# A change to a kernel

A Trainium2 kernel in raw Bass. Each change is traced through the code before it is run; then its result is given, and at the end why.

## The inputs

From the reference program:

~~~python
kernel_name = 'mk_xattn_ffn_d1_seqx_r2_d0a17a'
~~~

The reference program's inputs, by name, type and shape:

~~~text
x: float32 [4, 1024, 1024]
ctx_2048: float32 [4, 1024, 1024]
mask_Bx1xS2_ff0: float32 [4, 1, 1024]
L0_ffn_router_w: float32 [32, 1024]
L0_ffn_e_bias: float32 [32]
L0_ffn_W_gate: float32 [32, 1024, 512]
L0_ffn_W_up: float32 [32, 1024, 512]
L0_ffn_W_down: float32 [32, 512, 1024]
L0_ffn_shared_gate: float32 [1024, 1024]
L0_ffn_shared_up: float32 [1024, 1024]
L0_ffn_shared_down: float32 [1024, 1024]
~~~

## The kernel

This version passes the check below. Parts that the changes do not touch are left out, as marked.

~~~python
from contextlib import ExitStack
import numpy as np
import concourse.bass as bass
from concourse import mybir
ALU = mybir.AluOpType
ACT = mybir.ActivationFunctionType
AX = mybir.AxisListType
F32 = mybir.dt.float32
F16 = mybir.dt.float16
BF16 = mybir.dt.bfloat16
I32 = mybir.dt.int32
U32 = mybir.dt.uint32
P = 128
# ... lines 14 to 21 left out
X_SCALE = 2.0 ** 10
# ... lines 23 to 28 left out
def moe_kernel(nc, x, ctx_in, mask, router_t, e_bias, w_gate, w_up, w_down, sh_gate, sh_up, sh_down, out,
               xn_dram, slot_dram):
    T, D = x.shape
    E = router_t.shape[1]
    SI = sh_gate.shape[1]
    I = SI // 2
    TOPK, NGRP, TOPG = 4, 8, 3
    EPG = E // NGRP
    C = -(-(5 * T) // (4 * E))
    HC = C // 2
    TC = C - P
    TQ = P // TC
    TD = D // TQ
    G = 256
    NT = G // P
    GROUPS = T // G
    KD = D // P
    KS = SI // P
    KI = I // P
    BATCH_TILES = 8
    HALF = 512
    CH = 4
    XCHUNKS = T // (CH * P)
    CCHUNKS = XCHUNKS - 2
    COLS = 2 * E
    with ExitStack() as stack:
        def sb(name, shape, dt):
            return stack.enter_context(nc.sbuf_tensor(name, shape, dt))
        def sem(name):
            return stack.enter_context(nc.semaphore(name))
        W = sb("W", [P, 49152], F16)
        BIG = sb("BIG", [P, 24576], BF16)
        X = sb("X", [P, 2 * NT * D], F32)
        FR = sb("FR", [P, 4096], F32)
        XT = sb("XT", [P, 2 * KD * G], F16)
# ... lines 64 to 85 left out
        sc1 = sb("sc1", [P, 16], F32)
# ... lines 87 to 116 left out
        tab = sb("tab", [P, E, 2, 2], F32)
        tok = sb("tok", [P, E], F32)
        quarter = sb("quarter", [P, 1], F32)
        gidx = sb("gidx", [P, COLS], U32)
# ... lines 121 to 125 left out
        PS = [stack.enter_context(nc.psum_tensor(f"ps{i}", [P, 512], F32)) for i in range(8)]
        def wview(at, k, n):
            return W[:, at:at + k * n].rearrange("p (k n) -> p k n", k=k)
        SW = [[wview((2 * m + v) * 8192, 8, 1024) for v in range(2)] for m in range(3)]
        EW = [[[wview(b * 24576 + (2 * m + v) * 4096, KI if m == 2 else KD, D if m == 2 else I) for v in range(2)]
# ... lines 131 to 137 stand in the diff
        lift_x = XT[:, :].bitcast(F32)
        lift_ctx = [HH[:, :].bitcast(F32), W[:, 24576:28672].bitcast(F32)]
        ew_stage = [BIG[:, 4096 * m:4096 * (m + 1)].bitcast(F32) for m in range(6)]
        xbuf = [X[:, b * NT * D:(b + 1) * NT * D].rearrange("p (t d) -> p t d", t=NT) for b in range(2)]
        xn = [FR[:, j * D:(j + 1) * D] for j in range(NT)]
        xqT = FR[:, 2048:3072].bitcast(BF16).rearrange("p (k t) -> p k t", k=KD)
# ... lines 144 to 146 left out
        xT = [XT[:, v * KD * G:(v + 1) * KD * G].rearrange("p (k t) -> p k t", k=KD) for v in range(2)]
# ... lines 148 to 164 left out
        xn_quarters = xn_dram.rearrange("t (c d) -> (t c) d", c=TQ)
        peak_row = lg[0:1, 0:P]
        peak_in = [PS[n][0:1, 0:P] for n in range(2)]
        peak_out = [PS[n][:, P:P + 1] for n in range(2)]
        logit_ps = PS[2][:, 0:G]
        score_ps = PS[3][:, 0:NT * E]
        pos_ps = PS[5][:, 0:NT * E].rearrange("p (t e) -> p t e", t=NT)
        ld_small = sem("ld_small")
# ... lines 173 to 182 stand in the diff
        st_xn = [sem(f"st_xn{j}") for j in range(NT)]
        st_out = [sem(f"st_out{b}") for b in range(2)]
        st_slot = sem("st_slot")
        st_y = [sem(f"st_y{b}") for b in range(2)]
        consts_ready = sem("consts_ready")
        pool_step = sem("pool_step")
        x_sum, x_mean, x_square, x_norm, p1_done = map(sem, ("x_sum", "x_mean", "x_square", "x_norm", "p1_done"))
        a_lift = sem("a_lift")
        amax_ready, x_root, peak_across, peak_spread, peak_back, scales_ready = map(
            sem, ("amax_ready", "x_root", "peak_across", "peak_spread", "peak_back", "scales_ready"))
        sw_hi, sw_lo, rw_hi, rw_lo = map(sem, ("sw_hi", "sw_lo", "rw_hi", "rw_lo"))
        pe_gu, pe_xq, pe_xa, pe_xt, pe_dn, pe_lg, pe_lt, pe_pos = map(
            sem, ("pe_gu", "pe_xq", "pe_xa", "pe_xt", "pe_dn", "pe_lg", "pe_lt", "pe_pos"))
        a_v, a_cv, a_xq, a_xn, a_xh, a_sig, a_hh, a_lg, a_sc = map(
            sem, ("a_v", "a_cv", "a_xq", "a_xn", "a_xh", "a_sig", "a_hh", "a_lg", "a_sc"))
        d_pos = sem("d_pos")
        d_q, d_cq, d_x2, d_var, d_nb, d_xl, d_t, d_h, d_hl, d_out, d_picks, d_route, d_chain = map(
            sem, ("d_q", "d_cq", "d_x2", "d_var", "d_nb", "d_xl", "d_t", "d_h", "d_hl", "d_out", "d_picks",
                  "d_route", "d_chain"))
        a_hi, d_lo, t_xq, t_xn = map(sem, ("a_hi", "d_lo", "t_xq", "t_xn"))
        p_xm, p_rs, p_carry = map(sem, ("p_xm", "p_rs", "p_carry"))
        x_gu, x_xt, x_dn, x_hi, x_lo, x_sig, x_hh, x_xh, x_y, x_t, x_h, x_hl, x_xl = map(
            sem, ("x_gu", "x_xt", "x_dn", "x_hi", "x_lo", "x_sig", "x_hh", "x_xh", "x_y", "x_t", "x_h",
                  "x_hl", "x_xl"))
        def wait(eng, s, value):
            if isinstance(value, int) and value <= 0:
                return
            eng.wait_ge(s, value)
# ... lines 211 to 214 left out
        class Chain:
            def __init__(self, eng, s):
                self.eng, self.s, self.before, self.n = eng, s, 0, 0
            def do(self, ins):
                ins.then_inc(self.s, 1)
                self.n += 1
            def sync(self):
                self.eng.wait_ge(self.s, self.before + self.n)
            def link(self, ins):
                self.do(ins)
                self.sync()
            def close(self):
# ... lines 227 to 233 stand in the diff
        PEAKS = [("b", 0), ("x", 0), ("x", 1), ("b", 1), ("x", 2), ("c", 0), ("x", 3), ("c", 1), ("x", 4), ("c", 2),
                 ("x", 5), ("c", 3), ("x", 6), ("c", 4), ("c", 5), ("x", 7), ("b", 2), ("b", 3)]
        RING = [piece for piece in LOADS if piece[0] != "b"]
        RING_PEAKS = [piece for piece in PEAKS if piece[0] != "b"]
        def p1_at(piece):
            return RING.index(piece) % 6
        def p1_loads(piece):
            n = RING.index(piece)
            return sum(q[0] == "c" or q[1] > 1 for q in RING[n % 6:n + 1:6])
# ... lines 243 to 251 stand in the diff
            return (PS[2 + s][:, :] if s < 2 else et_tail).rearrange("p (k t) -> p k t", k=4 if s < 2 else KD)
        def rows(dram, start, count):
            return dram[bass.ds(start, count), :]
        block = stack.enter_context(nc.Block())
        @block.sync
        def _(sp):
            def p1_load(piece):
# ... lines 259 to 263 left out
                if kind == "x" and c < 2:
                    for t in range(CH):
                        at = (c * CH + t) * P
                        sp.dma_start(p1_slot[n][:, t * D:(t + 1) * D], x[at:at + P, :]).then_inc(ld_first[c * CH + t], 16)
# ... lines 268 to 271 left out
                sp.dma_start(ctx0[m].rearrange("p (t d) -> p t d", t=2),
                             ctx_in[m * 256:(m + 1) * 256, :].rearrange("(t p) d -> p t d", p=P)).then_inc(ld_c0[m], 16)
            def sw_load(n):
# ... lines 275 to 284 stand in the diff
                             .rearrange("(k p) i -> p k i", p=P)).then_inc(ld_sw[s], 16)
            def x_load(f, b):
                sp.dma_start(xbuf[b], rows(x, f * G, G).rearrange("(t p) d -> p t d", p=P)).then_inc(ld_x[b], 16)
            def ctx_load(t, slot):
                sp.dma_start(ctx_ring[slot], rows(ctx_in, t * P, P)).then_inc(ld_ctx[slot], 16)
            for piece in LOADS:
                if piece[0] == "b":
# ... lines 292 to 294 left out
                if piece == ("x", 4):
                    sp.wait_ge(consts_ready, 2)
                    sp.dma_start(out[T:T + C, :].rearrange("(t p) d -> p t d", p=HC),
                                 zeros.rearrange("p (t d) -> p t d", t=2)).then_inc(st_init, 16)
                    sp.dma_start(slot_dram.rearrange("(e s) w -> e s w", e=E), slot_init).then_inc(st_init, 16)
                if piece == ("c", 5):
                    x_load(0, 0)
            x_load(1, 1)
# ... lines 303 to 309 stand in the diff
            def ew_load(e, m):
                src = rows((w_gate, w_up, w_down)[m // 2], (e * 2 + m % 2) * P, P)
                sp.dma_start(ew_stage[m], src).then_inc(ld_ew[m], 16)
            def xn_stores(f):
                for j in range(NT):
                    wait(sp, a_xn, 2 * f + j + 1)
                    sp.dma_start(rows(xn_dram, f * G + j * P, P), xn[j]).then_inc(st_xn[j], 16)
            def xq_transposes(f):
                for j in range(NT):
                    sp.dma_start_transpose(xqT[:, :, j * P:(j + 1) * P], xq[j]).then_inc(t_xq, 16)
            def xn_stores_and_transposes(f):
                for v, ready in ((0, a_hi), (1, d_lo)):
                    sp.wait_ge(ready, 2 * f)
                    sp.dma_start(rows(xn_dram, f * G + v * P, P), xn[v]).then_inc(st_xn[v], 16)
                    for j in range(NT):
                        sp.dma_start_transpose(xT[v][:, :, j * P:(j + 1) * P], (xh, xl)[v][j]).then_inc(t_xn, 16)
            def group(g, r, front=True, ctx=2):
                first = isinstance(g, int) and g == 0
                if first:
                    sp.wait_ge(d_cq, 8)
                elif front:
# ... lines 331 to 343 stand in the diff
                    sp.wait_ge(d_cq, 9)
                if ctx == 2:
# ... lines 346 to 352 stand in the diff
                    xn_stores_and_transposes(g + 1)
                for j in range(NT):
                    if not front:
# ... lines 356 to 358 left out
                    wait(sp, d_out, 4 * g + 2 * j + 2)
                    sp.dma_start(rows(out, g * G + j * P, P), xbuf[r][:, j, :]).then_inc(st_out[r], 16)
# ... lines 361 to 366 left out
            for g in range(10, GROUPS - 1):
                group(g, g % 2, ctx=max(12 - g, 0))
            sp.wait_ge(pe_xa, 4 * GROUPS)
            for m in range(6):
                if m == 5:
                    sp.wait_ge(t_xn, 64 * (GROUPS - 1))
                ew_load(0, m)
# ... lines 374 to 382 stand in the diff
                ew_load(1, m)
            with sp.Fori(2, E) as e:
                for m in range(6):
                    wait(sp, x_lo, e * 6 + (m - 5))
# ... lines 387 to 390 left out
        def _(pool):
# ... lines 392 to 419 left out
            for c in range(XCHUNKS):
                for h in range(2):
                    cols = slice(c * CH + 2 * h, c * CH + 2 * h + 2)
                    pool.wait_ge(x_sum, 2 * c + h + 1)
                    gp.tensor_scalar(xmean[:, cols], xsum[:, cols], -1.0 / D, None, ALU.mult).then_inc(x_mean, 1)
                cols = slice(c * CH, (c + 1) * CH)
# ... lines 426 to 448 left out
            def fill_slots(g, front):
                pool.wait_ge(d_route, g + 1)
                pool_carry(2 * g + (2 if front else 1))
                for m in range(NT * TOPK):
                    gp.indirect_dma_start(out=slot_dram[:, :],
                                          out_offset=bass.IndirectOffsetOnAxis(ap=dest[:, m:m + 1], axis=0),
                                          in_=payload[:, m, :], in_offset=None,
                                          bounds_check=E * C - 1, oob_is_err=False).then_inc(st_slot, 16)
# ... lines 457 to 468 left out
                group(pair * 2 + 1, 1)
            for g in range(10, GROUPS):
                group(g, g % 2, front=g < GROUPS - 1)
# ... lines 472 to 483 stand in the diff
                gp.tensor_copy(gix[:, 2 * b:2 * b + 2], gidx[:, cols(e)]).then_inc(pool_step, 1)
                pool.wait_ge(pool_step, step)
                pool_carry(carries)
                for dst, src, u in ((xg[b], xn_dram, 0), (xgt[b], xn_quarters, 1)):
                    gp.indirect_dma_start(out=dst, out_offset=None, in_=src[:, :],
                                          in_offset=bass.IndirectOffsetOnAxis(ap=gix[:, 2 * b + u:2 * b + u + 1], axis=0),
                                          bounds_check=src.shape[0] - 1, oob_is_err=False).then_inc(ld_xg[b], 16)
            def scatter(e, b, step, carries):
                gp.tensor_copy(six[:, 2 * b:2 * b + 2], sidx[:, cols(e)]).then_inc(pool_step, 1)
# ... lines 493 to 495 left out
                for src, dst, u in ((ybuf[b], out, 0), (ytail[b], out_quarters, 1)):
                    gp.indirect_dma_start(out=dst[:, :],
                                          out_offset=bass.IndirectOffsetOnAxis(ap=six[:, 2 * b + u:2 * b + u + 1], axis=0),
                                          in_=src, in_offset=None, bounds_check=(T + C) * (TQ if u else 1) - 1,
                                          oob_is_err=True, compute_op=ALU.add).then_inc(st_y[b], 16)
            for j in range(NT):
                pool.wait_ge(st_xn[j], 16 * GROUPS)
            pool.wait_ge(d_lo, 2 * (GROUPS - 1))
# ... lines 504 to 509 stand in the diff
            ch.do(gp.tensor_scalar(wts_cols[:, :, 0:2], tab[:, :, 0, 1].unsqueeze(2).to_broadcast([P, E, 2]), DOWN_PROJ, None,
                                   ALU.mult))
            ch.do(gp.tensor_scalar(wts_cols[:, :, 2], tab[:, :, 1, 1], DOWN_PROJ, None, ALU.mult))
            ch.sync()
            gather(1, 1, SLOT_STEPS + 2, 2 * GROUPS + 1)
            for b in range(2):
                pool.wait_ge(st_out[b], 16 * GROUPS)
            def expert(e, b, more=True):
# ... lines 518 to 528 left out
                else:
                    wait(pool, st_y[1], e * 16)
# ... lines 531 to 556 left out
        def _(act):
            ac = nc.scalar
            def split_hi(n):
# ... lines 560 to 565 left out
                m, k0, k, ih = SW_PIECES[n]
# ... lines 567 to 570 left out
            for c in range(XCHUNKS):
# ... lines 572 to 574 left out
                for t in range(CH):
                    if c < 2:
                        act.wait_ge(ld_first[c * CH + t], 16)
                    n, at = c * CH + t, slot[:, t * D:(t + 1) * D]
                    ins = ac.activation(at, at, ACT.Copy, accum_out=xsum[:, n:n + 1])
# ... lines 580 to 584 left out
                for t in range(CH):
                    if t % 2 == 0:
                        act.wait_ge(x_mean, 2 * c + t // 2 + 1)
                    n, at = c * CH + t, slot[:, t * D:(t + 1) * D]
                    ins = ac.activation(at, at, ACT.Square, bias=xmean[:, n:n + 1], accum_out=xsq[:, n:n + 1])
                    if t % 2:
                        ins.then_inc(x_square, 1)
            def x_scaled(f, b):
                settle(act)
                act.wait_ge(ld_x[b], 16 * (f // 2 + 1) if isinstance(f, int) else (f - b) * 8 + 16)
                for j in range(NT):
# ... lines 596 to 602 left out
                    ac.activation(xn[j], xbuf[b][:, j, :], ACT.Identity, bias=b1[:, bass.ds(n, 1)],
                                  scale=a1[:, bass.ds(n, 1)]).then_inc(a_v, 1)
            def ctx_scaled(view):
                ac.activation(view, view, ACT.Copy, scale=sc1[:, 6:7]).then_inc(a_cv, 1)
            def xq_evac(f):
                wait(act, pe_xa, 4 * f)
                for j in range(NT):
                    act.wait_ge(pe_xq, 2 * f + j + 1)
                    ac.activation(xqT[:, :, j * P:(j + 1) * P],
                                  PS[6 + j][:, :].bitcast(BF16).rearrange("p (k t) -> p k t", k=KD),
                                  ACT.Copy).then_inc(a_xq, 1)
# ... lines 614 to 618 left out
            def xn_hi(f):
                for j in range(NT):
                    act.wait_ge(a_xn, 2 * f + j + 1)
                    ac.activation(xh[j], xn[j], ACT.Copy, scale=X_SCALE).then_inc(a_hi, 1)
            def xt_hi(f):
                for j in range(NT):
# ... lines 625 to 631 stand in the diff
                    act.wait_ge(d_cq, 2 * m - 2)
                ctx_scaled(ctx0[m])
                act.wait_ge(a_cv, m + 1)
                ac.activation(lift_ctx[m % 2], ctx0[m], ACT.Copy, scale=LIFT).then_inc(a_lift, 1)
# ... lines 636 to 638 left out
            for j in range(NT):
                act.wait_ge(a_v, j + 1)
                ac.activation(lift_x[:, j * D:(j + 1) * D], xn[j], ACT.Copy, scale=LIFT).then_inc(a_lift, 1)
# ... lines 642 to 651 left out
            def ring_scaled(slot, count):
                act.wait_ge(ld_ctx[slot], count)
                ctx_scaled(ctx_ring[slot])
            def group(g, r, front=True, ctx=2, weights=None):
# ... lines 656 to 662 stand in the diff
                    ac.activation(sig[ic % 2], PS[ic % 2][:, 0:G], ACT.Sigmoid, scale=UP_PROJ).then_inc(a_sig, 1)
                    act.wait_ge(d_h, 8 * g + ic + 1)
                    if ic == 0:
                        wait(act, pe_dn, 4 * g)
                    ac.activation(hT[0][:, ic, :], h32[ic % 2], ACT.Copy).then_inc(a_hh, 1)
                    if ic == 0:
                        act.wait_ge(pe_lg, g + 1)
                        ac.activation(lg[:, :], logit_ps, ACT.Copy, scale=UP_PROJ).then_inc(a_lg, 1)
                    if ic == 1:
                        act.wait_ge(pe_lt, g + 1)
                        wait(act, d_route, g)
                        ac.activation(s_sb[:, :, :], score_ps.rearrange("p (t e) -> p t e", t=NT),
# ... lines 675 to 680 stand in the diff
                        ring_scaled(0, 16)
                if ctx == 2 and not first:
                    ring_scaled(0, 16 * g + 32)
# ... lines 684 to 696 stand in the diff
            with act.Fori(1, 5) as pair:
                group(pair * 2, 0)
                group(pair * 2 + 1, 1)
            for g in range(10, GROUPS - 1):
                group(g, g % 2, ctx=max(12 - g, 0))
            def ew_hi(e, b, m, first=False):
                act.wait_ge(ld_ew[m], e * 16 + 16)
                if first and m == 0:
                    act.wait_ge(pe_gu, 8 * GROUPS)
                if not first:
                    wait(act, x_gu if m < 4 else x_dn, e * 4 - 4 if m < 4 else e * 3 - 3)
# ... lines 708 to 714 left out
                ac.activation(dst, stage, ACT.Copy, scale=W_SCALE).then_inc(x_hi, 1)
            def et_hi(e):
                for s in range(3):
                    act.wait_ge(x_xt, e * 3 + (s + 1))
                    ac.activation(et_part(eT[0], s), et_bank(s), ACT.Copy, scale=X_SCALE).then_inc(x_xh, 1)
# ... lines 720 to 763 left out
        def _(dve):
# ... lines 765 to 767 left out
            def abs_max(view, col):
                ins = ve.tensor_reduce(amax[:, col:col + 1], view, AX.X, ALU.max, apply_absolute_value=True)
                return ins
            def x_peak(c):
                slot = p1_slot[p1_at(("x", c))]
                for h in range(2):
                    dve.wait_ge(x_square, 2 * c + h + 1)
                    ins = ve.tensor_reduce(xpeak[:, c * CH + 2 * h:c * CH + 2 * h + 2],
# ... lines 776 to 789 left out
            def fp8_scale(n):
                at = 4 * n
# ... lines 792 to 807 left out
            def x_round(f, j, scratch):
                dve.wait_ge(a_v, 2 * f + j + 1)
                if isinstance(f, int) and f == 1:
                    dve.wait_ge(pe_xq, 2)
                else:
                    dve.wait_ge(t_xn, 64 * f - 64)
                wait(dve, d_q, 2 * f + j)
                fp8_round(xn[j], scratch, xq[j]).then_inc(d_q, 1)
# ... lines 816 to 843 left out
            def ctx0_round(m, tiles=2):
                dve.wait_ge(a_lift, 3 + m)
                for t in range(0, 2, tiles):
                    cols = slice(t * D, (t + tiles) * D)
                    fp8_round_lifted(ctx0[m][:, cols], lift_ctx[m % 2][:, cols],
                                     BIG[:, (2 * m + t) * D:(2 * m + t + tiles) * D]).then_inc(d_cq, tiles)
            fp8_scale(1)
            ve.tensor_tensor(sc1[:, 9:10], sc1[:, 3:4], sc1[:, 7:8], ALU.mult).then_inc(scales_ready, 1)
# ... lines 852 to 855 left out
            def split_lo(n):
                s, stage = sw_slot(n)
                m, k0, k, ih = SW_PIECES[n]
                dve.wait_ge(sw_hi, n + 1)
                cut = (slice(None), slice(k0, k0 + k), slice(ih * 512, (ih + 1) * 512))
                ve.scalar_tensor_tensor(out=SW[m][1][cut], in0=stage.rearrange("p (k i) -> p k i", k=k),
                                        scalar=W_SCALE, in1=SW[m][0][cut], op0=ALU.mult,
                                        op1=ALU.subtract).then_inc(sw_lo, 1)
            def add_cross(f, b, j):
                dve.wait_ge(p_xm, 16 * f + 16)
# ... lines 866 to 873 stand in the diff
                for h in range(2):
                    ch.do(ve.bn_stats(st2[:, j, h, :], xbuf[b][:, j, h * HALF:(h + 1) * HALF]))
                ch.sync()
                carry(ve, 1)
                ch.link(ve.bn_aggr(mv2[:, j, :], st2[:, j, :, :]))
                ve.tensor_scalar(ve2[:, j:j + 1], mv2[:, j, 1:2], LN_EPS, None, ALU.add).then_inc(d_var, 1)
            def shift(f, j):
                dve.wait_ge(p_rs, 2 * f + j + 1)
                ve.scalar_tensor_tensor(out=nb2[:, j:j + 1], in0=mv2[:, j, 0:1], scalar=-1.0, in1=rs2[:, j:j + 1],
                                        op0=ALU.mult, op1=ALU.mult).then_inc(d_nb, 1)
            def xn_lo(f, j):
# ... lines 885 to 899 stand in the diff
            ln2_stats(0, 0, 0)
            add_cross(0, 0, 1)
# ... lines 902 to 912 stand in the diff
                ch.link(ve.tensor_tensor(sc[:, :, :], s_sb[:, :, :], bias_sb[:, :].unsqueeze(1).to_broadcast([P, NT, E]),
                                         ALU.add))
                q = sc[:, :, :].rearrange("p t (g i) -> p (t g) i", i=EPG)
                ch.do(ve.tensor_tensor(g_a[:, :], q[:, :, 0], q[:, :, 1], ALU.max))
                ch.do(ve.tensor_tensor(g_b[:, :], q[:, :, 2], q[:, :, 3], ALU.max))
                ch.do(ve.tensor_tensor(g_c[:, :], q[:, :, 0], q[:, :, 1], ALU.add))
                ch.do(ve.tensor_tensor(g_d[:, :], q[:, :, 2], q[:, :, 3], ALU.add))
# ... lines 920 to 976 left out
            def route_slots(g):
# ... lines 978 to 984 left out
                wait(dve, st_slot, g * (16 * NT * TOPK))
# ... lines 986 to 995 left out
                ve.tensor_copy(sc1[:, 10:11], sc1[:, 9:10]).then_inc(d_route, 1)
            def add_shared(g, r, u):
                j, h = u // 2, u % 2
                at = xbuf[r][:, j, h * HALF:(h + 1) * HALF]
                dve.wait_ge(pe_dn, 4 * g + u + 1)
                ve.scalar_tensor_tensor(out=at, in0=PS[4 + u % 2][:, :], scalar=DOWN_PROJ, in1=at, op0=ALU.mult,
                                        op1=ALU.add).then_inc(d_out, 1)
            def ctx_round(g, t, slot, tiles):
                dve.wait_ge(a_cv, tiles - 4)
                wait(dve, pe_xa, 4 * g + 4)
                fp8_round(ctx_ring[slot], M_main, BIG[:, bass.ds((t & 15) * D, D)]).then_inc(d_cq, 1)
# ... lines 1007 to 1015 stand in the diff
                    ve.scalar_tensor_tensor(out=gup, in0=bank[:, G:2 * G], scalar=H_SCALE * UP_PROJ * UP_PROJ,
                                            in1=sig[ic % 2], op0=ALU.mult, op1=ALU.mult).then_inc(d_t, 1)
# ... lines 1018 to 1033 stand in the diff
                        read_positions(g)
                        route_slots(g)
                    dve.wait_ge(a_hh, n + 1)
                    ve.tensor_tensor(hT[1][:, ic, :], h32[ic % 2], hT[0][:, ic, :], ALU.subtract).then_inc(d_hl, 1)
# ... lines 1038 to 1049 stand in the diff
                    route_slots(g)
                if weights:
                    weights(0)
                add_shared(g, r, 0)
                if front:
                    xn_lo(g + 1, 0)
                    xn_lo(g + 1, 1)
                if ctx == 2:
                    if first:
                        ctx_round(0, 8, 0, 10)
                    else:
                        ctx_round(g, 2 * g + 10, 0, 2 * g + 11)
                if weights:
                    weights(1)
                add_shared(g, r, 1)
# ... lines 1065 to 1080 stand in the diff
            group(1, 1)
            ch.close()
            base = ch.before - 2 * STEPS
            with dve.Fori(1, 5) as pair:
                for r in range(2):
                    ch.before, ch.n = pair * (2 * STEPS) + (base + r * STEPS), 0
# ... lines 1087 to 1089 left out
            def ew_lo(e, b, m):
# ... lines 1091 to 1094 left out
                cut = (slice(None), slice((m % 2) * k, (m % 2) * k + k), slice(None))
# ... lines 1096 to 1109 left out
            def expert(e, b, more=True):
                for ic in range(KI):
                    bank = PS[ic % 2]
# ... lines 1113 to 1135 left out
        def _(pe):
            te = nc.tensor
            def product(out_ps, weights, data, chunks, cols, pieces=None):
                (whi, wlo), (xhi, xlo) = weights, data
                steps = [(a, b, k) for k in range(chunks) for a, b in ((whi, xhi), (whi, xlo), (wlo, xhi))]
                for n, (a, b, k) in enumerate(steps):
                    if pieces is not None and n in (0, len(steps) // 2):
                        pe.wait_ge(sw_lo, pieces + 1 + (n > 0))
                    ins = te.matmul(out_ps, a[:, k, cols], b[:, k, :], start=n == 0, stop=n == len(steps) - 1)
                return ins
            def down(out_ps, acts, weights, chunks, toks, cols, last_chunk=None, between=None):
                (hhi, hlo), (whi, wlo) = acts, weights
                steps = [(a, b, k) for k in range(chunks) for a, b in ((hhi, whi), (hhi, wlo), (hlo, whi))]
                for n, (a, b, k) in enumerate(steps):
# ... lines 1150 to 1153 left out
                    ins = te.matmul(out_ps, a[:, k, toks], b[:, k, cols], start=n == 0, stop=n == len(steps) - 1)
                return ins
            def xq_transpose(f):
                wait(pe, d_xl, 4 * f)
                for j in range(NT):
                    pe.wait_ge(d_q, 2 * f + j + 1)
                    bank = PS[6 + j][:, :].bitcast(BF16)
                    for k in range(KD):
                        ins = te.transpose(bank[:, k * P:(k + 1) * P], xq[j][:, k * P:(k + 1) * P], identb[:, :])
                    ins.then_inc(pe_xq, 1)
            def cross(f):
                batch = f >> 2
                pe.wait_ge(d_cq, batch * 8 + 8)
                wait(pe, a_lg, f)
                wait(pe, a_sc, f)
# ... lines 1169 to 1179 stand in the diff
                pe.wait_ge(a_xq, 2)
                for k in range(KD):
                    if k % 2 == 0 or k == KD - 1:
# ... lines 1183 to 1189 stand in the diff
                                ins.then_inc(pe_xa, 1)
            def xt_transpose(f, j):
                pe.wait_ge(a_xn, 2 * f + j + 1)
                for h in range(2):
# ... lines 1194 to 1202 stand in the diff
                pe.wait_ge(ld_xg[b], (e - b) * 16 + 32)
                for s in range(2):
                    for k in range(4):
                        ins = te.transpose(PS[2 + s][:, k * P:(k + 1) * P], xg[b][:, (4 * s + k) * P:(4 * s + k + 1) * P],
                                           identf[:, :])
                    ins.then_inc(x_xt, 1)
                quarters = et_tail.rearrange("p (c q t) -> p q c t", c=TQ, q=2)
                for q in range(2):
                    ins = te.transpose(quarters[:, q], xgt[b][:, q * P:(q + 1) * P], identf[:, :])
                ins.then_inc(x_xt, 1)
            def first_rows():
# ... lines 1214 to 1230 stand in the diff
                            for v in range(2):
                                ins = te.matmul(logit_ps[2 * E * v:2 * E * (v + 1), :], rw[:, k, :], xT[v][:, k, :],
                                                start=k == 0, stop=k == KD - 1)
                        ins.then_inc(pe_lg, 1)
                    if ic == 1:
                        pe.wait_ge(a_lg, g + 1)
                        for j in range(NT):
                            ins = te.matmul(score_ps[:, j * E:(j + 1) * E], lg[:, j * P:(j + 1) * P], sel[:, :],
                                            start=True, stop=True)
                        ins.then_inc(pe_lt, 1)
                    if ic == (KS - 1 if front else 3):
                        pe.wait_ge(d_picks, g + 1)
                        wait(pe, d_out, 4 * g)
                        wait(pe, d_route, g)
# ... lines 1245 to 1248 left out
                        te.matmul(pos_ps[:, 1, :], ones[:, :], cumb[:, :], start=False, stop=True).then_inc(pe_pos, 1)
# ... lines 1250 to 1283 left out
            def expert(e, b, more=True):
                pe.wait_ge(x_lo, e * 6 + 4)
                pe.wait_ge(x_xl, e * 3 + 3)
                for ic in range(KI):
                    wait(pe, x_h, e * 4 + (ic - 1 if ic > 1 else 0))
                    cols = slice(ic * P, (ic + 1) * P)
# ... lines 1290 to 1298 left out
                def main_rows(h, ks):
                    for k in ks:
                        for n, (a, w) in enumerate(passes):
                            ins = te.matmul(PS[4 + h][:, :], a[:, k, 0:P], w[:, k, h * HALF:(h + 1) * HALF],
                                            start=k == 0 and n == 0, stop=k == KI - 1 and n == 2)
                    return ins
                def tail_rows():
                    for k in range(KI):
                        for n, (a, w) in enumerate(passes):
                            for c in range(TQ):
                                ins = te.matmul(dn_tail[c * TC:(c + 1) * TC, :], a[:, k, P:C],
# ... lines 1310 to 1333 left out
def kernel(**inputs):
# ... lines 1335 to 1337 left out
    T, D = 4096, 1024
    def pieces(w):
        e, rows, cols = w.shape
        return w.reshape(e, 2, rows // 256, 128, cols).transpose(0, 1, 3, 2, 4).reshape(e * 256, rows // 256 * cols)
    data = {
# ... lines 1343 to 1362 left out
    args.append(nc.dram_tensor("slots", (32 * 160, 2), F32).ap())
# ... lines 1364 to 1366 left out
~~~

## The check

Each version is built for the chip and then run in the instruction-level simulator with its race detector on. The run must end, and the outputs must be finite and agree with the reference within bounds. A version can fail by a data race, a semaphore race, a deadlock, NaN or inf, wrong values, a read of memory that it has not written, or a refusal by the build. The simulator fills memory that was never written with NaN and refuses most reads of bytes that still belong to an earlier tile.

## Change 1, to the kernel above

~~~diff
--- before.py
+++ after.py
@@ -131,7 +131,7 @@
                for m in range(3)] for b in range(2)]
         p1_slot = [W[:, s * 8192:(s + 1) * 8192].bitcast(F32) for s in range(6)]
         sw_stage = [W[:, 32768 + 4096 * s:32768 + 4096 * (s + 1)].bitcast(F32) for s in range(4)]
-        sd_stage = [BIG[:, 10240 + 2048 * s:10240 + 2048 * (s + 1)].bitcast(F32) for s in range(3)]
+        sd_stage = [BIG[:, at:at + 2048].bitcast(F32) for at in (10240, 12288, 14336, 20480)]
         ctx0 = [BIG[:, 8192 + 4096 * m:8192 + 4096 * (m + 1)].bitcast(F32) for m in range(4)]
         ctx_ring = [BIG[:, 16384 + 2048 * s:16384 + 2048 * (s + 1)].bitcast(F32) for s in range(2)]
         M_main = BIG[:, 22528:24576].bitcast(F32)
@@ -173,10 +173,11 @@
         ld_first = [sem(f"ld_first{t}") for t in range(2 * CH)]
         ld_p1 = [sem(f"ld_p1_{s}") for s in range(6)]
         ld_c0 = [sem(f"ld_c0_{m}") for m in range(4)]
-        ld_sw = [sem(f"ld_sw{s}") for s in range(7)]
+        ld_sw = [sem(f"ld_sw{s}") for s in range(8)]
         ld_x = [sem(f"ld_x{b}") for b in range(2)]
         ld_ctx = [sem(f"ld_ctx{b}") for b in range(2)]
         ld_tab = sem("ld_tab")
+        ld_tab_rest = sem("ld_tab_rest")
         ld_ew = [sem(f"ld_ew{m}") for m in range(6)]
         ld_xg = [sem(f"ld_xg{b}") for b in range(2)]
         st_init = sem("st_init")
@@ -227,7 +228,8 @@
                 self.before, self.n = self.before + self.n, 0
         SW_PIECES = [(m, k, 4, ih) for ih in range(2) for m in range(2) for k in (0, 4)]
         SW_PIECES += [(2, k, 2, nh) for nh in range(2) for k in (0, 2, 4, 6)]
-        FIRST_SPLITS = [(4, 5), (6,), (7,), (8,), (9,), (10,), (11, 12), (13, 14), (15,)]
+        FIRST_HI = [(4, 5), (6,), (7,), (8, 9), (10,), (11,), (), (), (12, 13, 14, 15)]
+        FIRST_LO = [(4,), (5,), (6, 7), (), (), (), (), (8, 9, 10, 11), (12, 13), (14, 15)]
         sw_dram = [sh_gate, sh_up, sh_down]
         LOADS = [("x", 0), ("b", 0), ("x", 1), ("x", 2), ("b", 1), ("x", 3), ("c", 0), ("x", 4), ("c", 1), ("x", 5),
                  ("c", 2), ("x", 6), ("c", 3), ("x", 7), ("c", 4), ("c", 5), ("b", 2), ("b", 3)]
@@ -243,9 +245,14 @@
         def p1_freed(piece):
             return RING_PEAKS.index(piece) + 1
         def sw_slot(n):
-            return (n % 4, sw_stage[n % 4]) if n < 8 else (4 + (n - 8) % 3, sd_stage[(n - 8) % 3])
+            return (n % 4, sw_stage[n % 4]) if n < 8 else (4 + n % 4, sd_stage[n % 4])
         def sw_uses(n):
-            return n // 4 + 1 if n < 8 else (n - 8) // 3 + 1
+            return n // 4 + 1 if n < 8 else (n - 8) // 4 + 1
+        def xt_bank(j, h):
+            return PS[(2 if j else 6) + h][:, :]
+        def cross_bank(f, j, h):
+            first = isinstance(f, int) and f == 0
+            return PS[(2, 4 if first else 6)[j] + h][:, :]
         def et_part(view, s):
             return view[:, 4 * s:4 * s + 4, 0:P] if s < 2 else view[:, :, P:C]
         def et_bank(s):
@@ -275,10 +282,10 @@
                 s, stage = sw_slot(n)
                 if n < 8:
                     wait(sp, sw_lo, n - 3)
-                elif n < 11:
-                    wait(sp, d_cq, n - 6)
+                elif n < 12:
+                    wait(sp, d_cq, n - 6 if n < 11 else 7)
                 else:
-                    wait(sp, sw_lo, n - 2)
+                    wait(sp, sw_lo, n - 3)
                 m, k0, k, ih = SW_PIECES[n]
                 sp.dma_start(stage.rearrange("p (k i) -> p k i", k=k),
                              sw_dram[m][k0 * P:(k0 + k) * P, ih * 512:(ih + 1) * 512]
@@ -303,7 +310,7 @@
             sp.wait_ge(p1_done, max(p1_freed(piece) for piece in RING if p1_at(piece) > 3))
             for n in range(4):
                 sw_load(n)
-            for n in range(4, 11):
+            for n in range(4, 12):
                 sw_load(n)
             ctx_load(9, 1)
             ctx_load(8, 0)
@@ -331,13 +338,14 @@
                     wait(sp, st_out[1 - r], (g + r) * 16)
                     x_load(g + 1, 1 - r)
                 if first:
-                    sw_load(11)
-                    sw_load(12)
                     sp.wait_ge(d_q, 4)
                     xq_transposes(1)
-                    for n in range(13, 16):
+                    for n in range(12, 16):
                         sw_load(n)
                     xn_stores_and_transposes(1)
+                if isinstance(g, int) and g == 1:
+                    sp.wait_ge(d_cq, 10)
+                    ctx_load(11, 1)
                 if front and not first:
                     sp.wait_ge(d_q, 2 * g + 4)
                 elif first:
@@ -346,7 +354,7 @@
                     ctx_load(2 * g + 10, 0)
                 if front and not first:
                     xq_transposes(g + 1)
-                if ctx == 2:
+                if ctx == 2 and not first:
                     wait(sp, d_cq, 2 * g + 10)
                     ctx_load(2 * g + 11, 1)
                 if front and not first:
@@ -374,9 +382,10 @@
             sp.wait_ge(st_slot, 16 * NT * TOPK * GROUPS)
             with nc.allow_non_contiguous_dma(reason="the slot table is read once"):
                 slots = slot_dram.rearrange("(e s) w -> s e w", e=E)
-                sp.dma_start(tab[:, :, 0, :], slots[0:P]).then_inc(ld_tab, 16)
-                for c in range(TQ):
-                    sp.dma_start(tab[c * TC:(c + 1) * TC, :, 1, :], slots[P:C]).then_inc(ld_tab, 16)
+                for cut, loaded in ((slice(0, 2), ld_tab), (slice(2, E), ld_tab_rest)):
+                    sp.dma_start(tab[:, cut, 0, :], slots[0:P, cut]).then_inc(loaded, 16)
+                    for c in range(TQ):
+                        sp.dma_start(tab[c * TC:(c + 1) * TC, cut, 1, :], slots[P:C, cut]).then_inc(loaded, 16)
             group(GROUPS - 1, 1, front=False, ctx=0)
             for m in (4, 5):
                 sp.wait_ge(x_lo, m + 1)
@@ -472,12 +481,14 @@
             pool.wait_ge(ld_tab, 16 * (1 + TQ))
             tail = lambda view: view.rearrange("p (e u) -> p e u", u=2)[:, :, 1]
             main = lambda view: view.rearrange("p (e u) -> p e u", u=2)[:, :, 0]
-            ch.link(gp.tensor_scalar(tok[:, :], tab[:, :, 1, 0], float(T - 1), None, ALU.min))
-            ch.do(gp.tensor_scalar(main(gidx[:, :]), tab[:, :, 0, 0], float(T - 1), None, ALU.min))
-            ch.do(gp.tensor_scalar(tail(gidx[:, :]), tok[:, :], float(TQ), quarter[:, 0:1], ALU.mult, ALU.add))
-            ch.sync()
+            def gather_indices(cut):
+                ch.link(gp.tensor_scalar(tok[:, cut], tab[:, cut, 1, 0], float(T - 1), None, ALU.min))
+                ch.do(gp.tensor_scalar(main(gidx[:, :])[:, cut], tab[:, cut, 0, 0], float(T - 1), None, ALU.min))
+                ch.do(gp.tensor_scalar(tail(gidx[:, :])[:, cut], tok[:, cut], float(TQ), quarter[:, 0:1], ALU.mult, ALU.add))
+                ch.sync()
+            gather_indices(slice(0, 2))
             ch.close()
-            GATHER_STEPS, SLOT_STEPS = ch.before, ch.before + 4
+            GATHER_STEPS, SLOT_STEPS = ch.before, ch.before + 7
             def cols(e):
                 return bass.ds(e * 2, 2)
             def gather(e, b, step, carries):
@@ -504,6 +515,8 @@
             pool.wait_ge(t_xn, 64 * (GROUPS - 1))
             gather(0, 0, GATHER_STEPS + 1, 2 * GROUPS)
             ch.before += 1
+            pool.wait_ge(ld_tab_rest, 16 * (1 + TQ))
+            gather_indices(slice(2, E))
             ch.do(gp.tensor_copy(main(sidx[:, :]), tab[:, :, 0, 0]))
             ch.do(gp.tensor_scalar(tail(sidx[:, :]), tab[:, :, 1, 0], float(TQ), quarter[:, 0:1], ALU.mult, ALU.add))
             wts_cols = wts[:, :].rearrange("p (e u) -> p e u", u=3)
@@ -625,7 +638,7 @@
                     for h in range(2):
                         act.wait_ge(pe_xt, 4 * f + 2 * j + h + 1)
                         ac.activation(xT[0][:, 4 * h:4 * h + 4, j * P:(j + 1) * P],
-                                      PS[6 + h][:, :].rearrange("p (k t) -> p k t", k=4), ACT.Copy,
+                                      xt_bank(j, h).rearrange("p (k t) -> p k t", k=4), ACT.Copy,
                                       scale=X_SCALE).then_inc(a_xh, 1)
             def ctx0_scaled(m):
                 if m > 1:
@@ -656,7 +669,7 @@
                 first = isinstance(g, int) and g == 0
                 for ic in range(KS):
                     if first:
-                        for n in FIRST_SPLITS[ic]:
+                        for n in FIRST_HI[ic]:
                             split_hi(n)
                     act.wait_ge(pe_gu, 8 * g + ic + 1)
                     wait(act, d_t, 8 * g + (ic - 1 if ic > 1 else 0))
@@ -675,6 +688,8 @@
                                       ACT.Sigmoid).then_inc(a_sc, 1)
                         if front:
                             x_scaled(g + 1, 1 - r)
+                        if isinstance(g, int) and g == 1:
+                            ring_scaled(0, 32)
                     if ctx and ic == 3:
                         ring_scaled(1, 16 * g + 16)
                     if first and ic == 5:
@@ -684,13 +699,11 @@
                 if weights:
                     weights()
                 if first:
-                    for n in FIRST_SPLITS[KS]:
+                    for n in FIRST_HI[KS]:
                         split_hi(n)
                 if front:
                     ln2(g + 1, 1 - r)
                     xn_hi(g + 1)
-                if first:
-                    ring_scaled(0, 32)
             act.wait_ge(rw_lo, 1)
             group(0, 0)
             group(1, 1)
@@ -866,8 +879,7 @@
                 for h in range(2):
                     at = xbuf[b][:, j, h * HALF:(h + 1) * HALF]
                     dve.wait_ge(pe_xa, 4 * f + 2 * j + h + 1)
-                    bank = PS[4 + h] if j and isinstance(f, int) and f == 0 else PS[2 + h]
-                    ve.scalar_tensor_tensor(out=at, in0=bank[:, :], scalar=sc1[:, 9:10], in1=at,
+                    ve.scalar_tensor_tensor(out=at, in0=cross_bank(f, j, h), scalar=sc1[:, 9:10], in1=at,
                                             op0=ALU.mult, op1=ALU.add).then_inc(d_x2, 1)
             def ln2_stats(f, b, j):
                 dve.wait_ge(d_x2, 4 * f + 2 * j + 2)
@@ -885,15 +897,11 @@
                 dve.wait_ge(a_hi, 2 * f + (j - 1))
                 ve.scalar_tensor_tensor(out=xl[j], in0=xn[j], scalar=X_SCALE, in1=xh[j], op0=ALU.mult,
                                         op1=ALU.subtract).then_inc(d_lo, 1)
-            def residual(f, b):
-                for j in range(NT):
-                    add_cross(f, b, j)
-                    ln2_stats(f, b, j)
             def xt_lo(f, j):
                 for h in range(2):
                     dve.wait_ge(a_xh, 4 * f + 2 * j + h + 1)
                     ve.scalar_tensor_tensor(out=xT[1][:, 4 * h:4 * h + 4, j * P:(j + 1) * P],
-                                            in0=PS[6 + h][:, :].rearrange("p (k t) -> p k t", k=4), scalar=X_SCALE,
+                                            in0=xt_bank(j, h).rearrange("p (k t) -> p k t", k=4), scalar=X_SCALE,
                                             in1=xT[0][:, 4 * h:4 * h + 4, j * P:(j + 1) * P],
                                             op0=ALU.mult, op1=ALU.subtract).then_inc(d_xl, 1)
             add_cross(0, 0, 0)
@@ -902,11 +910,9 @@
             shift(0, 0)
             ln2_stats(0, 0, 1)
             shift(0, 1)
-            split_lo(0)
-            split_lo(1)
             xt_lo(0, 0)
             xt_lo(0, 1)
-            for n in range(2, 4):
+            for n in range(4):
                 split_lo(n)
             def route_groups(g):
                 dve.wait_ge(a_sc, g + 1)
@@ -1007,9 +1013,6 @@
             def group(g, r, front=True, ctx=2, weights=None):
                 first = isinstance(g, int) and g == 0
                 for ic in range(KS):
-                    if first:
-                        for n in FIRST_SPLITS[ic]:
-                            split_lo(n)
                     n = 8 * g + ic
                     bank = PS[ic % 2]
                     dve.wait_ge(a_sig, n + 1)
@@ -1018,16 +1021,21 @@
                     dve.wait_ge(d_t, n + 1)
                     wait(dve, a_hh, 8 * g + (ic - 1 if ic > 1 else 0))
                     ve.tensor_tensor(h32[ic % 2], gup, bank[:, 0:G], ALU.mult).then_inc(d_h, 1)
-                    if ic == 1:
+                    if first:
+                        for piece in FIRST_LO[ic]:
+                            split_lo(piece)
+                    if isinstance(g, int) and g == 1 and ic in (0, 2):
+                        ctx_round(1, 9 + ic // 2, 1 - ic // 2, 10 + ic // 2)
+                    if ic - first == 1:
                         route_groups(g)
-                    if ic == 2:
+                    if ic - first == 2:
                         route_experts()
-                    if ic == (5 if front else 2):
+                    if ic - first == (5 if front else 2):
                         route_picks()
-                    if ic == (5 if front else 3):
+                    if ic - first == (5 if front else 3):
                         route_weights()
-                    if front and ic in (3, 4):
-                        x_round(g + 1, ic - 3, M_main)
+                    if front and ic - first in (3, 4):
+                        x_round(g + 1, ic - first - 3, M_main)
                     if ctx and ic == 6 and not first:
                         ctx_round(g, 2 * g + 9, 1, 2 * g + 10)
                     if ic == 4 and not front:
@@ -1038,12 +1046,14 @@
                 if first:
                     read_positions(0)
                 if front:
-                    residual(g + 1, 1 - r)
+                    for j in range(NT):
+                        add_cross(g + 1, 1 - r, j)
+                        if first:
+                            for piece in FIRST_LO[KS + j]:
+                                split_lo(piece)
+                        ln2_stats(g + 1, 1 - r, j)
                     for j in range(NT):
                         shift(g + 1, j)
-                if first:
-                    for n in FIRST_SPLITS[KS]:
-                        split_lo(n)
                 if front and not first:
                     read_positions(g)
                 if front:
@@ -1065,16 +1075,10 @@
                 if weights:
                     weights(2)
                 add_shared(g, r, 2)
-                if first:
-                    dve.wait_ge(d_cq, 9)
-                    ctx_round(0, 9, 1, 10)
                 if weights:
                     weights(3)
                     et_lo(0)
                 add_shared(g, r, 3)
-                if first:
-                    dve.wait_ge(d_cq, 10)
-                    ctx_round(0, 10, 0, 11)
             ch.close()
             STEPS = GROUP_STEPS
             group(0, 0)
@@ -1169,11 +1173,9 @@
                 pe.wait_ge(t_xq, 32 * f)
                 for j in range(NT):
                     for h in range(2):
-                        if j:
-                            pe.wait_ge(d_x2, 4 * f + h + 1)
                         for k in range(KD):
                             ctx_at = (batch & 1) * (8 * D) + (k * D + h * HALF)
-                            ins = te.matmul(PS[2 + h][:, :], xqT[:, k, j * P:(j + 1) * P], BIG[:, bass.ds(ctx_at, HALF)],
+                            ins = te.matmul(cross_bank(f, j, h), xqT[:, k, j * P:(j + 1) * P], BIG[:, bass.ds(ctx_at, HALF)],
                                             start=k == 0, stop=k == KD - 1)
                         ins.then_inc(pe_xa, 1)
             def cross_first():
@@ -1183,7 +1185,7 @@
                         pe.wait_ge(d_cq, k + 2 if k < KD - 2 else k + 1)
                     for j in range(NT):
                         for h in range(2):
-                            ins = te.matmul(PS[2 + 2 * j + h][:, :], xqT[:, k, j * P:(j + 1) * P],
+                            ins = te.matmul(cross_bank(0, j, h), xqT[:, k, j * P:(j + 1) * P],
                                             BIG[:, k * D + h * HALF:k * D + (h + 1) * HALF],
                                             start=k == 0, stop=k == KD - 1)
                             if k == KD - 1:
@@ -1194,9 +1196,9 @@
                     if j == 0:
                         pe.wait_ge(a_xq, 2 * f + h + 1)
                     else:
-                        pe.wait_ge(d_xl, 4 * f + h + 1)
+                        pe.wait_ge(d_x2, h + 1)
                     for k in range(4):
-                        ins = te.transpose(PS[6 + h][:, k * P:(k + 1) * P], xn[j][:, (4 * h + k) * P:(4 * h + k + 1) * P],
+                        ins = te.transpose(xt_bank(j, h)[:, k * P:(k + 1) * P], xn[j][:, (4 * h + k) * P:(4 * h + k + 1) * P],
                                            identf[:, :])
                     ins.then_inc(pe_xt, 1)
             def et_transpose(e, b):
@@ -1214,17 +1216,44 @@
                 pe.wait_ge(a_lg, GROUPS)
                 pe.wait_ge(d_route, GROUPS)
                 et_transpose(0, 0)
+            def first_products():
+                xhi, xlo = xT
+                pe.wait_ge(sw_hi, 2)
+                for j in range(NT):
+                    pe.wait_ge(d_xl, 2 * j + 2)
+                    toks = slice(j * P, (j + 1) * P)
+                    for ic in range(2):
+                        for k in range(KD):
+                            for n, data in enumerate((xhi, xlo)):
+                                te.matmul(PS[ic][:, toks], SW[0][0][:, k, ic * P:(ic + 1) * P], data[:, k, toks],
+                                          start=j == 0 and k == 0 and n == 0, stop=False)
+                pe.wait_ge(sw_hi, 4)
+                for ic in range(2):
+                    for k in range(KD):
+                        for n, data in enumerate((xhi, xlo)):
+                            te.matmul(PS[ic][:, G:2 * G], SW[1][0][:, k, ic * P:(ic + 1) * P], data[:, k, :],
+                                      start=False, stop=False)
+                for piece in range(4):
+                    m, k0, count, _ = SW_PIECES[piece]
+                    pe.wait_ge(sw_lo, piece + 1)
+                    for ic in range(2):
+                        for k in range(k0, k0 + count):
+                            ins = te.matmul(PS[ic][:, m * G:(m + 1) * G], SW[m][1][:, k, ic * P:(ic + 1) * P],
+                                            xhi[:, k, :], start=False, stop=m == 1 and k == KD - 1)
+                        if piece == 3:
+                            ins.then_inc(pe_gu, 1)
             def group(g, r, front=True):
                 if isinstance(g, int) and g == 0:
-                    pe.wait_ge(d_xl, 4)
+                    first_products()
                 else:
                     pe.wait_ge(t_xn, 64 * g)
                 for ic in range(KS):
                     first = isinstance(g, int) and g == 0 and ic % 4 == 0
                     wait(pe, d_h, 8 * g + (ic - 1 if ic > 1 else 0))
                     cols = slice(ic * P, (ic + 1) * P)
-                    product(PS[ic % 2][:, 0:G], SW[0], xT, KD, cols, ic if first else None)
-                    product(PS[ic % 2][:, G:2 * G], SW[1], xT, KD, cols, ic + 2 if first else None).then_inc(pe_gu, 1)
+                    if not (isinstance(g, int) and g == 0 and ic < 2):
+                        product(PS[ic % 2][:, 0:G], SW[0], xT, KD, cols, ic if first else None)
+                        product(PS[ic % 2][:, G:2 * G], SW[1], xT, KD, cols, ic + 2 if first else None).then_inc(pe_gu, 1)
                     if ic == 0:
                         pe.wait_ge(d_x2, 4 * g + 4)
                         for k in range(KD):
~~~

### Trace

1. Hunks in order.
- `sd_stage` gains a fourth slot, BIG 20480:22528. `ld_sw` has 8 entries and `ld_tab_rest` is new.
- `FIRST_HI`/`FIRST_LO` replace `FIRST_SPLITS`. `sw_slot` and `sw_uses` go modulo 4. `xt_bank` and `cross_bank` are new.
- SP: load thresholds and order change, tile 11's load moves to group 1, and the slot table is read in two cuts.
- Pool: `gather_indices` runs over 0:2, then over 2:E, with `SLOT_STEPS` at +7.
- ACT: `xt_bank` is used, splits follow `FIRST_HI`, and tile 10's scaling moves to group 1.
- DVE: banks change, splits follow `FIRST_LO`, routing comes one `ic` later in group 0, tiles 9 and 10 are rounded in group 1, and two `d_cq` self-waits go.
- PE: `cross` loses its `d_x2` wait, `xt_transpose` waits on `d_x2`, and `first_products` is new.

2. Stage slot 3. `ctx0[3]` is BIG 20480:24576, so the slot is its first tile. Piece 11 waits for `d_cq` 7, which is six tiles from m=0..2 plus the first of m=3 (or 8 if rounded together). `M_main` starts at 22528 and the ring ends at 20480, so neither overlaps. Lines 144 to 146 (probably `xq`, `xh`, `xl`) are left out. Could `xh` or `xl` lie there? `xh(1)` needs `a_xn`, hence `shift(1,j)`, which DVE issues after `split_lo(15)`; `xl(1)` is written by DVE after that too. Either way the stage has been read.

3. Slot reuse. Piece 12 uses slot 0 and waits `sw_lo` 9, so piece 8 is done; piece 15 waits 12, so piece 11 is done. Semaphores 4..7 serve two loads each, and `sw_uses` gives 1 then 2. Pieces 4..7 wait `sw_lo` 1..4, as before.

4. `SW[2]` over `sw_stage`. `SW[2][0]` is W 32768:40960, which is stages 0 and 1; `SW[2][1]` is stages 2 and 3. `split_hi(8)` on ACT at ic 3 overwrites stage 0, last read by `split_lo(4)`. Is that ordered? ACT at ic 2 waited `d_h` 3, and DVE issues that `h32` after `split_lo(4)` (ic 0) and `split_lo(5)` (ic 1). The Trainium skill's tensor-engine page calls the VectorE queue strict FIFO, and `dve.wait_ge(d_t, n+1)` at ic 2 also follows both splits. So stages 0 and 1 are free for pieces 8 to 11. `split_lo(8..11)` at ic 7 writes stages 2 and 3; pieces 6 and 7 were read by DVE at ic 2, and by ACT before `sw_hi` 8. Waits inside `split_hi` (560-565) are left out.

5. Deadlock around the splits. PE ic 4 needs `sw_lo` 5..8. DVE does 6 and 7 at ic 2, needing `sw_hi` 8, which ACT gives at the start of ic 2; `d_h` 3 is given before those splits. Pieces 12..15 need `d_q` 4 (DVE ic 4 and 5, from `x_scaled` at ACT ic 1) and `sw_lo` 9..12 (ic 7). SP issues `xq_transposes(1)` before them, so `cross(1)` does not depend on these loads. DVE then does `add_cross(1,.,0)`, 12 and 13, `add_cross(1,.,1)`, 14 and 15; ACT's `FIRST_HI[8]` comes after its ic 7, needing `d_h` 8 and the loads of pieces 12..15. The lists have 9 and 10 entries, matching indices KS and KS+1. Where PE calls `cross` relative to `down` is left out; the former order also needed `pe_xa` 8 before `sw_lo` 16.

6. Routing delay. In group 0 picks come at DVE ic 6. PE ic 7 waits `d_picks` after issuing its product, and DVE ic 6 needs only `pe_gu` 7. `x_round` at 4 and 5 still fits, and the Chain step count is the same.

7. PSUM for group 0. Cross j=0 uses banks 2,3 and j=1 uses 4,5. `xt_transpose(0,1)` writes bank 2+h after `d_x2` h+1, which is DVE's read of that bank. j=0 writes 6+h after `a_xq` h+1. Logits then write bank 2 and scores bank 3, behind `d_xl` 4 in `first_products`, so `xt_lo(0,1)` has read both.

8. Cross for f≥1, j=1, uses banks 6,7, and the `d_x2` wait inside has gone. Is the previous read ordered? `cross(f)` follows PE's `pe.wait_ge(d_x2, 4 * g + 4)` in group g=f-1, so all of `add_cross(f-1)` is done. For f=1, `d_xl` 2 covers the transposes in 6,7. Banks 2,3 keep the `a_lg` and `a_sc` waits. The four products now need no mutual wait because they have four banks.

9. `first_products`. Per bank ic, the first matmul has `start=True` on columns 0:128. The Trainium skill's PSUM page says this clears the whole bank's bits, so columns 128:256 and 256:512 are overwritten at first touch and then added. Nothing restarts either bank. The terms are whi·xhi, whi·xlo and wlo·xhi, the same three. `sw_hi` 2 covers both halves of m=0, `sw_hi` 4 those of m=1, and `sw_lo` 1..4 the low pieces. The last matmul per bank (m=1, k=7) carries `stop` and increments `pe_gu`: 1 for ic 0, then 2 for ic 1. Columns 0:G never get their own `stop`; that page says `last_mm` has no effect, and the bank's final matmul has it. ic 2 and 3 rely on `sw_lo` 4, already awaited.

10. Context ring. `a_cv`: 4 from ctx0, tile 9 gives 5, tile 8 gives 6, tile 10 (group 1 ic 1) 7, tile 11 (ic 3) 8, tile 12 9. Rounds wait 6, 6, 7, 8, 9, which match. Tile 10 loads after `d_cq` 9. Tile 11 loads in slot 1 after `d_cq` 10, given by DVE group 1 ic 0. Tile 12 loads in slot 0 after `d_q` 6, and DVE's tile 10 round at ic 2 precedes those `x_round` calls. Tile 13 waits `d_cq` 12. Group 2 scales slot 1 at 48: loads 9, 11, 13. SP loads x(2) before waiting `d_cq` 10, so no cycle arises.

11. Removed `d_cq` 9 and 10 self-waits guarded the `M_main` scratch. Between tile 8 and tile 9 DVE now has `dve.wait_ge(d_t, 9)` on a later instruction of its own; between 9 and 10, and between 10 and `x_round(2,0)`, further `d_t` waits. Tile 10's output, BIG 10240:11264, falls in stage slot 0, whose piece 12 was split in group 0.

12. Slot table. Each cut has 1+4 DMAs, 80 per semaphore, awaited in full. Cut 0:2 covers experts 0 and 1. Steps: three to GATHER, one copy, then 3+2+2=7, then gather 1's copy: GATHER+9 equals `SLOT_STEPS + 2`. `sidx` and `wts` are read after `ld_tab_rest`.

13. Weighing. No fault appeared. The riskiest access is `split_hi(8)` over stage 0, closed by `act.wait_ge(d_h, 8 * g + ic + 1)` at ic 2; next is the shared-bank accumulation. Left-out PE and split lines keep some doubt. The forecast is a pass.

Verdict before the run: it passes the check (chance of passing: 82 in 100).

### Result

The version passed the check. It also gave the right result on a Trainium2 chip.

## Why change 1 passed

A near version failed with a semaphore race:

~~~text
SemaphoreRace: Pool (I-1034) waits for semaphore $131 ld_tab >= 80, which can be met by SP (I-408) (incremented it to 16), SP (I-409) (incremented it to 32), SP (I-410) (incremented it to 48), SP (I-411) (incremented it to 64), SP (I-412) (incremented it to 80) and also by SP (I-413) (incremented it to 96), SP (I-414) (incremented it to 112), SP (I-415) (incremented it to 128), SP (I-416) (incremented it to 144), SP (I-417) (incremented it to 160): on hardware the wait may pass after either.
~~~

From that version to this one:

~~~diff
--- before.py
+++ after.py
@@ -178,4 +178,5 @@
         ld_ctx = [sem(f"ld_ctx{b}") for b in range(2)]
         ld_tab = sem("ld_tab")
+        ld_tab_rest = sem("ld_tab_rest")
         ld_ew = [sem(f"ld_ew{m}") for m in range(6)]
         ld_xg = [sem(f"ld_xg{b}") for b in range(2)]
@@ -382,8 +383,8 @@
             with nc.allow_non_contiguous_dma(reason="the slot table is read once"):
                 slots = slot_dram.rearrange("(e s) w -> s e w", e=E)
-                for cut in (slice(0, 2), slice(2, E)):
-                    sp.dma_start(tab[:, cut, 0, :], slots[0:P, cut]).then_inc(ld_tab, 16)
+                for cut, loaded in ((slice(0, 2), ld_tab), (slice(2, E), ld_tab_rest)):
+                    sp.dma_start(tab[:, cut, 0, :], slots[0:P, cut]).then_inc(loaded, 16)
                     for c in range(TQ):
-                        sp.dma_start(tab[c * TC:(c + 1) * TC, cut, 1, :], slots[P:C, cut]).then_inc(ld_tab, 16)
+                        sp.dma_start(tab[c * TC:(c + 1) * TC, cut, 1, :], slots[P:C, cut]).then_inc(loaded, 16)
             group(GROUPS - 1, 1, front=False, ctx=0)
             for m in (4, 5):
@@ -515,5 +516,5 @@
             gather(0, 0, GATHER_STEPS + 1, 2 * GROUPS)
             ch.before += 1
-            pool.wait_ge(ld_tab, 32 * (1 + TQ))
+            pool.wait_ge(ld_tab_rest, 16 * (1 + TQ))
             gather_indices(slice(2, E))
             ch.do(gp.tensor_copy(main(sidx[:, :]), tab[:, :, 0, 0]))
~~~

Splitting the slot-table read in two lets expert 0's gathers start once experts 0 and 1 are loaded; `gather(1, 1, ...)` still follows the wait on `ld_tab_rest`. The danger is what the early wait can count. With TQ = 4 (C = 160, TC = 32), each cut issues 1 + 4 DMAs of 16, so 80.

In the near version both cuts incremented `ld_tab`: SP (I-408) to (I-412) carry it to 80, and (I-413) to (I-417) to 160. All ten are issued without a wait between them, so `pool.wait_ge(ld_tab, 16 * (1 + TQ))` could pass on increments of the second cut while part of `tab[:, 0:2]` had not landed. That is the message: the wait for 80 "can be met by" either set. The Trainium skill's DMA page gives the chip-side rule: engines finish independently, and with DMAs in flight on one semaphore, later completions can fill an earlier count.

The passing version pairs each cut with its own semaphore in `for cut, loaded in ((slice(0, 2), ld_tab), (slice(2, E), ld_tab_rest))`. Each semaphore then totals exactly 80, so either wait needs its full set. `pool.wait_ge(ld_tab_rest, 16 * (1 + TQ))` stands before `gather_indices(slice(2, E))` and the `sidx` copy, which reads all experts.

The trace in hindsight. The forecast was right. Step 12 decided it: 1 + 4 DMAs per cut, 80 per semaphore, "awaited in full"; it did not name the shared-semaphore danger, and step 13 ranked `split_hi(8)` riskiest instead.

Step 10 holds at "Tile 12 loads in slot 0 after `d_q` 6, and DVE's tile 10 round at ic 2 precedes those `x_round` calls": the wait `2 * g + 4` is 6 at g = 1, and the order holds since tile 10's round is at ic 2 and `x_round` at 3 and 4. So the order stands.

Recounted: `SLOT_STEPS + 2` is GATHER + 9, `a_cv` 6, 6, 7, 8, 9 agrees.

Steps 2, 4 and 5 rested partly on left-out lines; the pass settles their doubts for the simulator, and the chip run gave the right result.

To carry over. When one batch of DMAs is split so that a consumer can start after the first part, check that the early wait's semaphore is incremented by that part alone, or that the later DMAs are issued only after that wait or after the increments that it counts.
